# A change to a kernel

A Trainium2 kernel in raw Bass. Each change is traced through the code before it is run; then its result is given, and at the end why.

## The inputs

From the reference program:

~~~python
kernel_name = 'mk_macaron_d1_jaxref_r8_57dfd8'
~~~

The reference program's inputs, by name, type and shape:

~~~text
L0_attn_hidden_states: float32 [4, 1024, 128]
L0_attn_Wq: float32 [128, 128]
L0_attn_bq: float32 [128]
L0_attn_Wk: float32 [128, 128]
L0_attn_bk: float32 [128]
L0_attn_Wv: float32 [128, 128]
L0_attn_bv: float32 [128]
L0_attn_Wo: float32 [128, 128]
L0_attn_bo: float32 [128]
L0_ffn_gate_w: float32 [8, 128]
L0_ffn_w_gate: float32 [8, 512, 128]
L0_ffn_w_up: float32 [8, 512, 128]
L0_ffn_w_down: float32 [8, 128, 512]
~~~

## The kernel

This version passes the check below. Parts that the changes do not touch are left out, as marked.

~~~python
import numpy as np
import concourse.bass as bass
from concourse import mybir
from concourse.alu_op_type import AluOpType as ALU
from contextlib import ExitStack
F32 = mybir.dt.float32
BF16 = mybir.dt.bfloat16
I32 = mybir.dt.int32
ACT = mybir.ActivationFunctionType
AX = mybir.AxisListType
B, N, D = 4, 1024, 128
E, I = 8, 512
CAP = N // E * 2
H, HD = 16, 8
P = 128
CH = N // P
T = B * CH
IC = I // P
SH = CAP // P
HB = 2
HT = HB * CH
ROWS_H = HB * E
EPS = 1e-5
SCALE = float(HD) ** -0.5
G = 4
NQ = B * G
ROUNDS = 10
NF = 11 + ROUNDS
NIT = 4 * E
RUN = 2 * E
EARLY = 12
TURN = 46
ROWS = 51
LD = 16 * 19
# ... lines 35 to 48 left out
    for i, key in enumerate([("p", 2, 0), ("p", 2, 1)] + [("f", 2, n) for n in range(5, NF)]):
# ... lines 50 to 66 left out
    window = {(0, 20): ("T", 0), (0, 21): ("T", 1), (0, 26): ("T", 2), (0, 27): ("T", 3), (1, 2): ("m",)}
    for u, at in ((4, 22), (5, 28), (6, 36), (7, 40)):
        for i in range(4):
            window[divmod(at + i, 32)] = ("PR", u, i)
    win = {window[at]: i for i, at in enumerate(sorted(window))}
    return place, late, side, behind, ring, m, window, win
def program(nc, t, x1, out, zd, qk, vp, md, ud):
    ctx = ExitStack()
    with ctx:
        def sb(name, shape, dt):
            return ctx.enter_context(nc.sbuf_tensor(name, shape, dt))
        def pb(name, shape, dt=F32):
            return ctx.enter_context(nc.psum_tensor(name, shape, dt))
        def sem(name):
            return ctx.enter_context(nc.semaphore(name))
        place, late, side, behind, ring, RINGS, window, win = tables()
        X = sb("X", [P, T, D], F32)
# ... lines 84 to 86 left out
        Z = sb("Z", [P, HT, D], F32)
        ZT = sb("ZT", [P, HT * P], F32)
# ... lines 89 to 148 left out
        cos = sb("cos", [P, N], F32)
        sin = sb("sin", [P, N], F32)
        wq = sb("wq", [P, 2, D], F32)
        wqT = sb("wqT", [P, 2, D], F32)
        wr = sb("wr", [P, 2, D], F32)
        bq = sb("bq", [P, 2], F32)
        br = sb("br", [P, 2], F32)
        wv = sb("wv", [P, D], F32)
        bvc = sb("bvc", [P, 1], F32)
# ... lines 158 to 169 left out
        U = [sb(f"U{i}", [P, N], F32) for i in range(3)]
# ... lines 171 to 175 left out
        mT = sb("mT", [96, P], BF16)
        scr = sb("scr", [P, 4, N], F32)
        num, den = scr[:, 0:2, :], scr[:, 2:4, :]
        xt = Pt[:, 0, 0, :].rearrange("p (i n) -> p i n", i=2)
        ye = Pt[:, 0, 1, :].rearrange("p (k d) -> p k d", d=D)
        ye = [ye[:, 0:4, :], ye[:, 4:8, :]]
        sg = Pt[:, 1, 0, :].rearrange("p (i n) -> p i n", i=2)
        hid = [Pt[:, 2 + i, :, :].rearrange("p a (b n) -> p (a b) n", b=2) for i in range(2)]
        pS = pb("pS", [P, 3, 512])
        pA = [pb(f"pA{i}", [P, 2, 512]) for i in range(2)]
        pO = pb("pO", [P, 512])
        pG = [pS[:, 0, :], pS[:, 1, :]]
        pU = [pS[:, 2, :], pO[:, :]]
        pI, pT = pA[0][:, 0, :], pA[0][:, 1, :]
        sidebank, pY = pA[1][:, 0, :], pA[1][:, 1, :]
# ... lines 191 to 215 left out
        s_w = [sem(f"w{i}") for i in range(2)]
        s_xtr = sem("xtr")
        s_xt = sem("xt")
        s_gate = sem("gate")
        s_up = sem("up")
        s_silu = sem("silu")
        s_hid = sem("hid")
        s_down = sem("down")
        s_held = sem("held")
        s_ye = sem("ye")
        s_scat = [sem(f"scat{b}") for b in range(B)]
        s_bvb = sem("bvb")
        s_wr = sem("wr")
        s_win = sem("win")
        s_winr = sem("winr")
        s_v = sem("v")
        s_vs = sem("vs")
        s_vst = sem("vst")
        s_mul = sem("mul")
        s_roped = sem("roped")
        s_hi = sem("hi")
        s_rest = sem("rest")
        s_mid = sem("mid")
        s_parts = sem("parts")
        s_partst = [sem(f"partst{i}") for i in range(2)]
        s_ld = [sem(f"ld{i}") for i in range(3)]
        s_pO = sem("pO")
        s_pool = sem("pool")
        s_A = sem("A")
        s_Ar = sem("Ar")
        s_mp = sem("mp")
        s_mx = sem("mx")
        s_rows = sem("rows")
        s_mt = sem("mt")
        s_mT = sem("mT")
        s_md = sem("md")
        s_mrow = [sem(f"mrow{i}") for i in range(3)]
        s_S = sem("S")
# ... lines 254 to 261 left out
        def by_batch(a):
            return a.rearrange("(b c p) d -> b p c d", c=CH, p=P)
        def bank_of_use(key):
            return pA[ring[key] % 2][:, 0, :] if key in ring else sidebank
        def written(key):
            return (s_A, ring[key] + 1) if key in ring else (s_side, side[key] + 1)
        def was_read(key):
            return (s_Ar, ring[key] + 3) if key in ring else (s_room, side[key] + 1)
        def signal_read(key):
            return s_Ar if key in ring else s_room
        def tiles(i):
            return slice(i % B * CH, (i % B + 1) * CH)
        def turned(i):
            b, g = i % B, 2 * (i % 2) + 1
            if i // B == 1:
                return (s_side, side["s", 1 + g] + 1) if b < 2 else (s_win, win["T", g] + 1)
            return written(("f", i // 2 if i < B else i // 2 - 2, g))
        def batches(j):
            h = j // E % 2
            return 2 * h, 2 * h + 1
        def adds_before(j):
            return 256 * (j // RUN) + 32 * (j % E)
        def bank_of(k, n):
            return (65 * k + n + (n >= TURN)) % 3
        block = ctx.enter_context(nc.Block())
        @block.sync
        def _(sp):
            x_in, x2_out = by_batch(t["x"]), by_batch(out)
            x1_in, zd_out = [[by_batch(a)[b] for a in halves_of for b in range(HB)] for halves_of in (x1, zd)]
            def load_x(b, a):
                sp.dma_start(X[:, b * CH:(b + 1) * CH, :], a[b]).then_inc(s_x[b], 16)
            def load_weights(j):
                if j >= 2:
                    sp.wait_ge(s_down, j - 1)
                e, p = j % E, j % 2
                sp.dma_start(wg[p][:, :], t["w_gate"][e]).then_inc(s_w[p], 16)
                sp.dma_start(wu[p][:, :], t["w_up"][e]).then_inc(s_w[p], 16)
                sp.dma_start(wd[p][:, :, :], t["w_down"][e].rearrange("(i p) d -> p i d", p=P)).then_inc(s_w[p], 16)
            def store_z(i):
                sp.wait_ge(s_zlo, i + 1)
                sp.wait_ge(s_zhi, i + 1)
                sp.dma_start(zd_out[i % B], Z[:, i % 2 * CH:(i % 2 + 1) * CH, :]).then_inc(s_zst, 16)
# ... lines 304 to 326 left out
            def store_parts(u):
                b, op = u // 2, u % 2
                sp.wait_ge(s_parts, u + 1)
                for g in range(G):
                    for r in range(2):
                        sp.dma_start(qk[op, b * G + g, r].rearrange("k p n -> p k n"),
                                     parts[32 * g + 16 * r:32 * g + 16 * r + 16, u % 2, :, :]).then_inc(s_partst[u % 2], 16)
            def store_values(b):
                if b < 2:
                    sp.wait_ge(*was_read(("s", 10 * b + 14)))
                else:
                    sp.wait_ge(s_vs, 2 * b - 2)
                sp.dma_start(vp[b * G:(b + 1) * G].rearrange("g p f -> p g f"),
                             vst.rearrange("p g c h k -> p g (c h k)")).then_inc(s_vst, 16)
            def load(q):
# ... lines 342 to 360 left out
                sp.dma_start(Vst[k][:, :, :, :].rearrange("p c h k -> p (c h k)"), vp[q]).then_inc(s_ld[k], 16)
            def maxima(q):
                k = q % 3
                sp.wait_ge(s_mT, q + 1)
                sp.dma_start(md, mT[:, :]).then_inc(s_md, 16)
                sp.wait_ge(s_md, 16 * q + 16)
                for r in range(2):
                    sp.dma_start(Qst[k][64 * r + 48:64 * r + ROWS, :, :],
                                 md.rearrange("(j r t c) n -> r t j (c n)", j=2, r=2, t=3)[r]).then_inc(s_mrow[k], 16)
            def store(q):
                k = q % 3
                sp.wait_ge(s_U, 2 * q + 3)
                for kind in range(2):
                    for h in range(4):
                        rows = slice(32 * h + 8 * kind, 32 * h + 8 * kind + 8)
                        sp.dma_start(ud[kind, q, h], U[k][rows, :]).then_inc(s_ust[k], 16)
            def load_results(b):
                end = min(G * (b + 1), NQ - 1)
                for k in range(3):
                    sp.wait_ge(s_ust[k], 16 + 128 * len(range(k, end, 3)))
                if b >= 2:
                    sp.wait_ge(*written(("p", b - 2, 1)))
                for a, kind in ((num, 0), (den, 1)):
                    sp.dma_start(a[0:32 * (end - G * b), b % 2, :],
                                 ud[kind, b * G:end].rearrange("q h d n -> (q h d) n")).then_inc(s_nd[b % 2], 16)
            def last_group(half):
                cols = slice(half * 512, (half + 1) * 512)
                sp.wait_ge(s_U, 2 * NQ + half)
                for a, kind in ((num, 0), (den, 1)):
                    for h in range(4):
                        sp.dma_start(a[96 + 8 * h:104 + 8 * h, 1, cols],
                                     U[(NQ - 1) % 3][32 * h + 8 * kind:32 * h + 8 * kind + 8, cols]).then_inc(s_nd[1 - half], 16)
            def write_out(b):
                sp.wait_ge(*was_read(("p", b, 1)))
                sp.dma_start(x2_out[b], X[:, b * CH:(b + 1) * CH, :]).then_inc(s_out[b], 16)
# ... lines 396 to 425 left out
            for q in range(1, NQ):
# ... lines 427 to 432 left out
                if q + 1 < NQ:
                    maxima(q + 1)
                if q in (5, 9, 13):
                    load_results(q // 4 - 1)
# ... lines 437 to 451 left out
        def _(pool):
            GP = nc.gpsimd
            GP.memset(ones[:, :], 1.0).then_inc(s_fill, 1)
            GP.memset(halves[:, :, :], 0.5).then_inc(s_fill, 1)
            rows = [(vst, 1.0), (onesm[:, :, :], 1.0)]
            for i in range(2):
                rows += [(Kst[i][64 * r + 32:64 * r + 64, :, :], -1.0) for r in range(2)]
            for n, (a, value) in enumerate(rows):
                GP.memset(a, value).then_inc(s_rows, 1)
                pool.wait_ge(s_rows, n + 1)
            def gather(j):
                p = j % 2
                if j % E == 0:
                    pool.wait_ge(s_zst, 32 * (j // E + 1))
                pool.wait_ge(s_idx, j + 1)
                if j >= 2:
                    pool.wait_ge(s_xtr, j - 1)
                pool.sem_inc(s_held, 1)
                for k in range(HB * SH):
                    pool.indirect_dma_start(
                        xg[p][:, k, :], None, zd[j // E % 2], bass.IndirectOffsetOnAxis(idx[j % 4][:, k:k + 1], 0)
                    ).then_inc(s_gath[p], 16)
            def scatter(j):
                acc = x1[j // E] if j < RUN else out
                rows = idxo if j >= NIT - E else idx
                if j == 0:
                    pool.wait_ge(s_copy, 32)
                pool.wait_ge(s_ye, j + 1)
                for b in batches(j):
                    if j >= RUN and j % E == 0:
                        pool.wait_ge(s_out[b], 16)
                    if adds_before(j):
                        pool.wait_ge(s_scat[b], adds_before(j))
                pool.sem_inc(s_held, 1)
                for k in range(HB * SH):
                    pool.indirect_dma_start(
                        acc, bass.IndirectOffsetOnAxis(rows[j % 4][:, k:k + 1], 0),
                        ye[j % 2][:, k, :], None, compute_op=ALU.add
                    ).then_inc(s_scat[batches(j)[k // SH]], 16)
            def gains(hh):
# ... lines 492 to 497 left out
                n = 6 * hh
                GP.tensor_tensor(half[:, :, :], affc[:, :, :], halves[:, :, :], ALU.mult).then_inc(s_vals, 1)
                pool.wait_ge(s_vals, n + 1)
                GP.tensor_copy(v[:, :, 2], flat(half)).then_inc(s_vals, 1)
                pool.wait_ge(s_vals, n + 2)
                GP.tensor_tensor(flat(res[0]), flat(half), v[:, :, 2], ALU.subtract).then_inc(s_vals, 1)
                pool.wait_ge(s_vals, n + 3)
                GP.tensor_copy(v[:, :, 3], flat(res[0])).then_inc(s_vals, 1)
                pool.wait_ge(s_vals, n + 4)
                GP.tensor_tensor(flat(res[1]), flat(res[0]), v[:, :, 3], ALU.subtract).then_inc(s_vals, 1)
                pool.wait_ge(s_vals, n + 5)
                GP.tensor_copy(v[:, :, 4], flat(res[1])).then_inc(s_vals, 1)
            def rest(u):
                pool.wait_ge(s_hi, u + 1)
                GP.tensor_tensor(scr[:, 2 + u % 2, :], scr[:, u % 2, :], parts[:, u % 2, 0, :], ALU.subtract).then_inc(s_rest, 1)
            def lowest(u):
                pool.wait_ge(s_mid, u + 1)
                GP.tensor_tensor(parts[:, u % 2, 2, :], scr[:, 2 + u % 2, :], parts[:, u % 2, 1, :], ALU.subtract).then_inc(s_parts, 1)
            def products(u):
                pool.wait_ge(s_winr, win["PR", u, 1] + 1)
                GP.tensor_tensor(scr[:, u % 2, :], scr[:, u % 2, :], cos[:, :], ALU.mult).then_inc(s_mul, 1)
                pool.wait_ge(s_winr, win["PR", u, 3] + 1)
                GP.tensor_tensor(scr[:, 2 + u % 2, :], scr[:, 2 + u % 2, :], sin[:, :], ALU.mult).then_inc(s_mul, 1)
            def maxima(q):
                pool.wait_ge(s_mx, q + 1)
                pool.wait_ge(s_mt, q + 1)
                GP.tensor_tensor(mparts[:, :, 0, :], mx[:, :, :], onesm[:, :, :], ALU.mult).then_inc(s_pool, 1)
                pool.wait_ge(s_pool, 3 * q + 1)
                GP.tensor_tensor(mres[:, :, :], mx[:, :, :], mparts[:, :, 0, :], ALU.subtract).then_inc(s_pool, 1)
                pool.wait_ge(s_pool, 3 * q + 2)
                GP.tensor_tensor(mparts[:, :, 1, :], mres[:, :, :], onesm[:, :, :], ALU.mult).then_inc(s_pool, 1)
                pool.wait_ge(s_pool, 3 * q + 3)
                GP.tensor_tensor(mparts[:, :, 2, :], mres[:, :, :], mparts[:, :, 1, :], ALU.subtract).then_inc(s_mp, 1)
            def add_bias(b):
                pool.wait_ge(s_zhi, B + b + 1)
                for n in range(b * CH, (b + 1) * CH):
                    last = GP.tensor_tensor(X[:, n, :], X[:, n, :], bo[:, :], ALU.add)
                last.then_inc(s_xb, 1)
            def normalise(i):
                pool.wait_ge(s_shift, i + 1)
                pool.wait_ge(*turned(i - 2))
                pool.wait_ge(s_zst, 64)
                for n in range(CH):
                    r = i % B * CH + n
                    last = GP.tensor_scalar(Z[:, i % 2 * CH + n, :], X[:, r, :], mv[:, r, 0:1], rstd[:, r:r + 1],
                                            ALU.subtract, ALU.mult)
                    if n == CH // 2 - 1:
                        last.then_inc(s_zlo, 1)
                last.then_inc(s_zhi, 1)
# ... lines 547 to 549 left out
            gather(1)
            pool.wait_ge(s_aconst, 16 * 10)
            GP.tensor_tensor(bvb[:, :], ones[:, :], bvc[:, 0:1].to_broadcast([P, D]), ALU.mult).then_inc(s_bvb, 1)
            for it in range(RUN):
                if 13 <= it:
                    lowest(it - 13)
                if it in (12, 13):
                    rest(it - 12)
                if it:
                    scatter(it - 1)
                if it + 2 < RUN:
                    gather(it + 2)
                if it == 2:
                    gains(1)
                if it in (14, 15):
                    rest(it - 12)
            scatter(RUN - 1)
            lowest(3)
            products(4)
            products(5)
            maxima(0)
            rest(4)
            lowest(4)
            products(6)
            rest(5)
            lowest(5)
            products(7)
            rest(6)
            lowest(6)
            pool.wait_ge(s_vst, 16 * B)
            pool.wait_ge(s_parts, 7)
            for r in range(2):
                GP.memset(Kst[2][64 * r + 32:64 * r + 64, :, :], -1.0).then_inc(s_rows, 1)
                pool.wait_ge(s_rows, 7 + r)
            rest(7)
            lowest(7)
            pool.wait_ge(s_wr, 1)
            for q in range(1, NQ):
                maxima(q)
                if q <= B:
                    add_bias(q - 1)
                if q == 13:
                    normalise(8)
                    normalise(9)
                if q == 14:
# ... lines 595 to 608 left out
        def _(act):
            S = nc.scalar
            def deviation(i):
                act.wait_ge(s_ve, i + 1)
                S.activation(sd[:, tiles(i)], veps[:, tiles(i)], ACT.Sqrt).then_inc(s_sd, 1)
            def normalise(i, first=0):
                act.wait_ge(s_shift, i + 1)
                if i >= 2:
                    act.wait_ge(*turned(i - 2))
                    if i in (2, 3, 4, 5, 10, 11):
                        act.wait_ge(s_zst, 32 * min(i // 2, 3))
                for n in range(first, CH):
                    r = i % B * CH + n
                    last = S.activation(Z[:, i % 2 * CH + n, :], X[:, r, :], ACT.Identity, bias=shift[:, r:r + 1], scale=rstd[:, r:r + 1])
                    if n == CH // 2 - 1:
                        last.then_inc(s_zlo, 1)
                last.then_inc(s_zhi, 1)
            def front(hh, n):
                key = ("f", hh, n)
                if n < 4:
                    act.wait_ge(*written(key))
                    S.activation(ZT[:, n * 512:(n + 1) * 512], sidebank, ACT.Copy).then_inc(s_room, 1)
                elif n == 4:
                    act.wait_ge(*was_read(key))
                    S.activation(lexp[:, :, :], lsub[:, :, :], ACT.Exp).then_inc(s_lexp, 1)
                elif n < 7:
                    act.wait_ge(*written(key))
                    S.activation(affT[:, (n - 5) * 512:(n - 4) * 512], sidebank, ACT.Copy).then_inc(s_room, 1)
            def values_out(u, bank):
                if u % 2 == 0 and u >= 2:
                    act.wait_ge(s_vst, 16 * (u // 2))
                if u == 0:
                    act.wait_ge(s_rows, 1)
                for g in range(G):
                    last = S.activation(vst[:, g, 4 * (u % 2):4 * (u % 2) + 4, :, 0:8],
                                        bank.rearrange("p (k g h d) -> p g k h d", k=4, g=4, h=4)[:, g], ACT.Copy)
                return last
            def high(u):
                act.wait_ge(s_roped, u + 1)
                if u >= 2:
                    act.wait_ge(s_partst[u % 2], 128 * (u // 2))
                S.activation(parts[:, u % 2, 0, :], scr[:, u % 2, :], ACT.Copy).then_inc(s_hi, 1)
            def middle(u):
                act.wait_ge(s_rest, u + 1)
                S.activation(parts[:, u % 2, 1, :], scr[:, 2 + u % 2, :], ACT.Copy).then_inc(s_mid, 1)
            def setup(m):
                key = ("s", m)
                if 1 <= m < 5:
                    act.wait_ge(*written(key))
                    S.activation(ZT[:, (m - 1) * 512:m * 512], sidebank, ACT.Copy).then_inc(s_room, 1)
                elif m >= 5 and (m - 5) % 5 == 4:
                    u = (m - 5) // 5
                    act.wait_ge(*written(key))
                    values_out(u, sidebank).then_inc(s_room, 1)
                    high(u)
            def between(it, k):
                key = place.get((it, k))
                if key and key[0] == "f":
                    front(key[1], key[2])
# ... lines 668 to 695 left out
            def turn_tokens(j):
                act.wait_ge(s_xtr, j + 1)
                if j >= 2:
                    act.wait_ge(s_up, 4 * (j - 1))
                S.activation(xt[:, j % 2, :], pT, ACT.Copy).then_inc(s_xt, 1)
# ... lines 701 to 714 left out
                        if not last:
                            turn_tokens(it + 1)
                        between(it, 3)
                between(it, 4)
            deviation(0)
            normalise(0, 4)
            deviation(1)
            normalise(1, 4)
            for n in range(8):
                front(0, n)
            act.wait_ge(s_lexp, 1)
            S.activation(warm[:, :], sd[:, 0:8], ACT.Silu)
            turn_tokens(0)
            for it in range(RUN):
                expert(it)
            middle(3)
            def window_use(key):
                act.wait_ge(s_win, win[key] + 1)
                return pS[:, win[key] % 3, :]
            def turned_half(g):
                S.activation(ZT[:, g * 512:(g + 1) * 512], window_use(("T", g)), ACT.Copy).then_inc(s_winr, 1)
            def projected(u, i):
                if i == 0:
                    act.wait_ge(s_rest, u - 1)
                if i == 2:
                    act.wait_ge(s_parts, u - 1)
                bias = (bq, br)[i // 2]
                S.activation(scr[:, 2 * (i // 2) + u % 2, i % 2 * 512:(i % 2 + 1) * 512], window_use(("PR", u, i)), ACT.Identity,
                             bias=bias[:, u % 2:u % 2 + 1]).then_inc(s_winr, 1)
            def value_rows(u):
                act.wait_ge(s_v, u - 3)
                values_out(u, pO[:, :]).then_inc(s_vs, 1)
            deviation(6)
            deviation(7)
            act.wait_ge(s_sd, 8)
            S.activation(warm[:, :], sd[:, 0:8], ACT.Exp)
            normalise(6)
            turned_half(0)
            turned_half(1)
            normalise(7)
            for i in range(4):
                projected(4, i)
            value_rows(4)
            turned_half(2)
            turned_half(3)
            for i in range(4):
                projected(5, i)
            value_rows(5)
            high(4)
            act.wait_ge(s_mt, 2)
            S.activation(mT[:, :], window_use(("m",))[0:96, 0:64].bitcast(BF16), ACT.Copy).then_inc(s_mT, 1)
            act.wait_ge(s_mT, 1)
            act.nop().then_inc(s_winr, 1)
            projected(6, 0)
            projected(6, 1)
            middle(4)
            projected(6, 2)
            projected(6, 3)
            value_rows(6)
            high(5)
            projected(7, 0)
            projected(7, 1)
            middle(5)
            projected(7, 2)
            projected(7, 3)
            value_rows(7)
            act.nop().then_inc(s_exp, 2)
            for k in range(3):
                act.nop().then_inc(s_ust[k], 16)
            act.nop().then_inc(s_U, 1)
            def result(q, half):
                k = q % 3
                act.wait_ge(s_pv, 16 * q + 8 * half + 12)
                act.wait_ge(s_ust[k], 128 * (q // 3) + 16)
                S.activation(U[k][:, half * 512:(half + 1) * 512], pO[:, :], ACT.Copy).then_inc(s_U, 1)
            def group(q):
                k = q % 3
                for s in range(16):
                    for j in range(2):
                        act.wait_ge(s_S, 32 * q + 2 * s + j + 1)
                        act.wait_ge(s_pv, 16 * q + s + 1)
                        for r in range(2):
                            S.activation(Pt[:, s % 4, j, r * 512:(r + 1) * 512], pS[:, bank_of(k, 4 * s + 2 * j + r), :], ACT.Exp,
                                         scale=SCALE).then_inc(s_exp, 1)
                        if j and s == 1 and q:
# ... lines 800 to 802 left out
                        if 4 * s + 2 * j + 2 == TURN and q + 1 < NQ:
                            act.wait_ge(s_mt, q + 3)
                            act.wait_ge(s_md, 16 * q + 16)
                            S.activation(mT[:, :], pS[0:96, (65 * k + TURN) % 3, 0:64].bitcast(BF16), ACT.Copy).then_inc(s_mT, 1)
                    if q == 0 and s == 1:
                        high(6)
# ... lines 809 to 831 left out
        def _(pe):
            M = nc.tensor
            done = [0]
            def open_bank(key):
                if key in ring:
                    pe.wait_ge(s_Ar, ring[key] + 1)
                else:
                    assert side[key] == done[0], key
                    done[0] += 1
                    if side[key]:
                        pe.wait_ge(s_room, side[key])
                return bank_of_use(key), written(key)[0]
# ... lines 844 to 879 left out
            def project(op, w, a, bank):
                return M.matmul(bank, w[:, op, :], ZT[:, a * 512:(a + 1) * 512], start=True, stop=True)
            def project_values(u, bank):
                b, op = u // 2, u % 2
                for k in range(4):
                    c = b % 2 * CH + 4 * op + k
                    last = M.matmul(bank[:, k * D:(k + 1) * D], ZT[:, c * P:(c + 1) * P], wv[:, :], start=True, stop=True)
                return last
# ... lines 888 to 909 left out
            def project_out(b, g):
                bank, sem = open_bank(("p", b, g))
                pe.wait_ge(s_ctx, b + 1 if b < 3 else b + 1 + g)
                for k in range(4):
                    last = M.matmul(bank[:, k * D:(k + 1) * D], num[:, b % 2, (4 * g + k) * P:(4 * g + k + 1) * P], wo[:, :],
                                    start=True, stop=True)
                last.then_inc(sem, 1)
            def use(key):
                if key[0] == "f":
                    front(key[1], key[2])
                elif key[0] == "s":
                    setup(key[1])
                else:
                    project_out(key[1], key[2])
            def between(it, k):
                if (it, k) in place:
                    use(place[it, k])
            def compact(j):
                if j:
                    pe.wait_ge(s_idx, j)
                for b in range(HB):
                    pe.wait_ge(s_onehot, 2 * j + b + 1)
                    for s in range(SH):
                        for c in range(CH):
                            last = M.matmul(pI[:, (b * SH + s) * 5:(b * SH + s + 1) * 5],
                                            onehot[:, b, c, s * P:(s + 1) * P], valsE[:, c * HB + b, :],
                                            start=(c == 0), stop=(c == CH - 1))
                last.then_inc(s_comp, 1)
            def turn_tokens(j):
                pe.wait_ge(s_gath[j % 2], 64 * (j // 2 + 1))
                if j:
                    pe.wait_ge(s_xt, j)
                for k in range(4):
                    last = M.transpose(pT[:, k * P:(k + 1) * P], xg[j % 2][:, k, :], ident[:, :])
                last.then_inc(s_xtr, 1)
            def gate_up(it, u):
                p, n = it % 2, 4 * it + u
                if u == 0:
                    pe.wait_ge(s_xt, it + 1)
                    pe.wait_ge(s_w[p], 48 * (it // 2 + 1))
                if n >= 2:
                    pe.wait_ge(s_hid, n - 1)
                M.matmul(pG[u % 2], wg[p][:, u * P:(u + 1) * P], xt[:, p, :], start=True, stop=True).then_inc(s_gate, 1)
                M.matmul(pU[u % 2], wu[p][:, u * P:(u + 1) * P], xt[:, p, :], start=True, stop=True).then_inc(s_up, 1)
            def down(j, ks):
                p = j % 2
                if ks[0] == 0:
                    pe.wait_ge(s_hid, 4 * j + 4)
                    if j:
                        pe.wait_ge(s_ye, j)
                for k in ks:
                    for i in range(IC):
                        last = M.matmul(pY[:, k * D:(k + 1) * D], hid[p][:, i, k * P:(k + 1) * P], wd[p][:, i, :],
                                        start=(i == 0), stop=(i == IC - 1))
                if ks[-1] == 3:
                    last.then_inc(s_down, 1)
# ... lines 966 to 999 left out
            def piece(q, a):
                k, j, c, half = q % 3, a // 16, (a // 2) % 8, a % 2
                pe.wait_ge(s_Ar, ring[q, a] + 1)
                for r in range(2):
                    last = M.matmul(pA[ring[q, a] % 2][:, r, :], Qst[k][64 * r:64 * r + 48, j, c * P:(c + 1) * P],
                                    Kst[k][64 * r:64 * r + 48, j, half * 512:(half + 1) * 512], start=True, stop=True)
                last.then_inc(s_A, 1)
                if (q, a) in behind:
                    use(behind[q, a])
            def turn_maxima(q, bank):
                pe.wait_ge(s_mp, q)
                return M.transpose(pS[0:96, bank, 0:64].bitcast(BF16), mparts[:, :, :, :].rearrange("p h t c -> p (h t c)"),
                                   identb[:, :])
            def window_use(key):
                n = win[key]
                if n >= 3:
                    pe.wait_ge(s_winr, n - 2)
                bank = pS[:, n % 3, :]
                if key[0] == "T":
                    g = key[1]
                    pe.wait_ge((s_zlo, s_zhi)[g % 2], 7 + g // 2)
                    for k in range(4):
                        last = M.transpose(bank[:, k * P:(k + 1) * P], Z[:, 4 * g + k, :], ident[:, :])
                elif key[0] == "PR":
                    u, i = key[1:]
                    b, op = u // 2, u % 2
                    if i == 0:
                        pe.wait_ge(s_winr, win["T", 2 * (b - 2) + 1] + 1)
                    last = project(op, (wq, wr)[i // 2], 2 * (b - 2) + i % 2, bank)
                else:
                    pe.wait_ge(s_mp, 1)
                    last = turn_maxima(1, n % 3)
                    last.then_inc(s_mt, 1)
                    pe.nop().then_inc(s_win, 1)
                    return
                last.then_inc(s_win, 1)
                if key[0] == "PR" and key[2] == 3:
                    u = key[1]
                    if u > 4:
                        pe.wait_ge(s_vs, u - 4)
                    project_values(u, pO[:, :]).then_inc(s_v, 1)
# ... lines 1041 to 1047 left out
            for a in range(32 + EARLY):
# ... lines 1049 to 1052 left out
                if (q, a % 32) in window:
                    window_use(window[q, a % 32])
            pe.wait_ge(s_winr, len(win))
            pe.wait_ge(s_vs, 4)
            pe.wait_ge(s_pO, 1)
# ... lines 1058 to 1117 left out
        def _(dve):
            V = nc.vector
            chain = [0]
            def mark(ins):
                chain[0] += 1
                ins.then_inc(s_dve, 1)
                return chain[0]
            def link(ins):
                dve.wait_ge(s_dve, mark(ins))
            def moments(i):
# ... lines 1128 to 1139 left out
                link(last)
                V.tensor_scalar(veps[:, tiles(i)], mv[:, tiles(i), 1], EPS, None, ALU.add).then_inc(s_ve, 1)
            def scale_and_shift(i):
                dve.wait_ge(s_sd, i + 1)
                link(V.reciprocal(rstd[:, tiles(i)], sd[:, tiles(i)]))
                V.scalar_tensor_tensor(shift[:, tiles(i)], mv[:, tiles(i), 0], -1.0, rstd[:, tiles(i)], ALU.mult, ALU.mult).then_inc(s_shift, 1)
            def compare(r, candidate):
                scan = mark(V.tensor_scalar(ge[:, :], affT[:, :], candidate.bitcast(F32), None, ALU.is_ge, ALU.add,
                                            accum_out=count[:, :]))
                if r:
                    link(V.tensor_tensor(thr[:, :], thr[:, :], step[:, :], ALU.bitwise_or))
                dve.wait_ge(s_dve, scan)
                V.tensor_scalar(passed[:, :], count[:, :], float(CAP), None, ALU.is_ge).then_inc(s_cnt, 1)
                if r + 1 < ROUNDS:
                    link(V.tensor_tensor(thrlow[:, :], thr[:, :], digits[:, r + 1:r + 2], ALU.bitwise_or))
            def front(hh, n):
# ... lines 1156 to 1176 left out
                elif n < 8 + ROUNDS:
                    r = n - 8
                    V.tensor_scalar(step[:, :], bank[:, 0:1], float(1 << (3 * (ROUNDS - 1 - r))), None, ALU.mult).then_inc(signal_read(key), 1)
                    dve.wait_ge(*was_read(key))
                    if r + 1 < ROUNDS:
                        link(V.tensor_tensor(cand[:, :], thrlow[:, :], step[:, :], ALU.bitwise_or))
                        compare(r + 1, cand[:, :])
                    else:
                        link(V.tensor_tensor(thr[:, :], thr[:, :], step[:, :], ALU.bitwise_or))
                        at = thr[:, :].bitcast(F32)
                        V.tensor_scalar(gt[:, :], affE[:, :], at, None, ALU.is_gt, ALU.add, accum_out=cgt[:, :])
                        V.tensor_scalar(eq[:, :], affE[:, :], at, None, ALU.is_equal, ALU.add, accum_out=ceq[:, :]).then_inc(s_cnt, 1)
                elif n == 8 + ROUNDS:
                    V.tensor_scalar(need[:, :], bank[:, 0:1], -1.0, float(CAP), ALU.mult, ALU.add)
# ... lines 1191 to 1196 left out
                elif n == 9 + ROUNDS:
                    V.tensor_copy(seloff[:, :], bank[:, 0:1]).then_inc(signal_read(key), 1)
                    dve.wait_ge(*was_read(key))
                    link(V.tensor_tensor_scan(rank[:, :], ones[:, :], sel[:, :], seloff[:, :], ALU.mult, ALU.add))
                    V.tensor_tensor(slotp[:, :], rank[:, :], sel[:, :], ALU.mult).then_inc(s_slotp, 1)
                else:
                    V.tensor_scalar(slotT[hh % 2][:, :, :].rearrange("p t e -> p (t e)"), bank[:, 0:P], -1.0, None,
                                    ALU.add).then_inc(signal_read(key), 1)
                    dve.wait_ge(*was_read(key))
            def affinities(hh):
# ... lines 1207 to 1210 left out
                for b in range(HB):
                    ts = slice(b * CH, (b + 1) * CH)
                    last = V.tensor_tensor(aff[:, :, :, b * E:(b + 1) * E],
                                           lexp[:, ts, :].unsqueeze(2).to_broadcast([P, CH, 8, E]),
                                           lrec[:, ts].unsqueeze(2).unsqueeze(3).to_broadcast([P, CH, 8, E]), ALU.mult)
                last.then_inc(s_aff, 1)
                for b in range(HB):
                    ts = slice(b * CH, (b + 1) * CH)
                    last = V.tensor_tensor(affc[:, :, b * E:(b + 1) * E], lexp[:, ts, :],
                                           lrec[:, ts].unsqueeze(2).to_broadcast([P, CH, E]), ALU.mult)
                last.then_inc(s_affc, 1)
            def expert_values(j):
                hh = j // E
                dve.wait_ge(s_vals, 6 * (hh + 1))
                V.tensor_copy(slotE[:, :], slotT[hh % 2][:, :, j % E])
                link(V.tensor_copy(valsE[:, :, :], vals[hh % 2][:, :, j % E, :]))
            def onehots(quarter):
                b = quarter // 2
                for c in range(4 * (quarter % 2), 4 * (quarter % 2) + 4):
                    last = V.tensor_scalar(onehot[:, b, c, :], slots[:, :], slotE[:, c * HB + b:c * HB + b + 1], None, ALU.is_equal)
                if quarter % 2:
                    last.then_inc(s_onehot, 1)
            def pick(j):
                r = j % 4
                dve.wait_ge(s_comp, j + 1)
                if j >= 4:
                    for b in batches(j - 4):
                        dve.wait_ge(s_scat[b], adds_before(j - 4) + 32)
                link(V.tensor_copy(picked[r][:, :, :], pI[:, 0:5 * HB * SH].rearrange("p (k f) -> p k f", f=5)))
                V.tensor_tensor(idx[r][:, :], picked[r][:, :, 0], picked[r][:, :, 1], ALU.add).then_inc(s_idx, 1)
                if j >= NIT - E:
                    V.scalar_tensor_tensor(idxo[r][:, :], picked[r][:, :, 0], float(HB * N), picked[r][:, :, 1], ALU.add, ALU.add)
                link(V.tensor_tensor(gsum[:, :], picked[r][:, :, 2], picked[r][:, :, 3], ALU.add))
                link(V.tensor_tensor(gain[r][:, :], gsum[:, :], picked[r][:, :, 4], ALU.add))
            def outputs(j):
                dve.wait_ge(s_down, j + 1)
                if j >= 2:
                    for b in batches(j - 2):
                        dve.wait_ge(s_scat[b], adds_before(j - 2) + 32)
                for k in range(HB * SH):
                    last = V.tensor_scalar(ye[j % 2][:, k, :], pY[:, k * D:(k + 1) * D], gain[j % 4][:, k:k + 1], None, ALU.mult)
                last.then_inc(s_ye, 1)
            def hidden(it, u):
                n = 4 * it + u
                dve.wait_ge(s_silu, n + 1)
                dve.wait_ge(s_up, n + 1)
                if u == 0 and it >= 2:
                    dve.wait_ge(s_down, it - 1)
                V.tensor_tensor(hid[it % 2][:, u, :], sg[:, u % 2, :], pU[u % 2], ALU.mult).then_inc(s_hid, 1)
            def setup(m):
                key = ("s", m)
                if m == 0:
                    dve.wait_ge(*written(key))
                    V.tensor_copy(wr[:, :, :].rearrange("p o d -> p (o d)"), sidebank[:, 0:2 * D])
                    V.tensor_copy(br[:, :], sidebank[:, 256:258])
                    V.tensor_tensor(bo[:, :], bo[:, :], sidebank[:, 384:512], ALU.add).then_inc(s_room, 1)
                    dve.wait_ge(*was_read(key))
                    dve.nop().then_inc(s_wr, 1)
                if m < 5 or (m - 5) % 5 == 4:
                    return
                u, i = divmod(m - 5, 5)
                op, a = u % 2, i % 2
                cols = slice(a * 512, (a + 1) * 512)
                dve.wait_ge(*written(key))
                if i == 0 and u >= 2:
                    dve.wait_ge(s_rest, u - 1)
                if i == 2 and u >= 2:
                    dve.wait_ge(s_parts, u - 1)
                bias, angle = ((bq, cos), (br, sin))[i // 2]
                V.scalar_tensor_tensor(scr[:, 2 * (i // 2) + u % 2, cols], sidebank, bias[:, op:op + 1], angle[:, cols],
                                       ALU.add, ALU.mult).then_inc(s_room, 1)
                if i == 3:
                    dve.wait_ge(*was_read(key))
                    add_products(u)
            def add_products(u):
                V.tensor_tensor(scr[:, u % 2, :], scr[:, u % 2, :], scr[:, 2 + u % 2, :], ALU.add).then_inc(s_roped, 1)
            def add_to_x(b, g):
                key = ("p", b, g)
                dve.wait_ge(*written(key))
                dve.wait_ge(s_xb, b + 1)
                xs = X[:, b * CH + 4 * g:b * CH + 4 * g + 4, :]
                V.tensor_tensor(xs, xs, bank_of_use(key).rearrange("p (k d) -> p k d", k=4), ALU.add).then_inc(signal_read(key), 1)
            def invert(b, n):
                cols = slice(n * P, (n + 1) * P)
                return V.reciprocal(den[:, b % 2, cols], den[:, b % 2, cols])
            def context(b, half):
                cols = slice(half * 512, (half + 1) * 512)
                V.tensor_tensor(num[:, b % 2, cols], num[:, b % 2, cols], den[:, b % 2, cols], ALU.mult).then_inc(s_ctx, 1)
            def use(key):
                if key[0] == "f":
                    front(key[1], key[2])
                elif key[0] == "s":
                    setup(key[1])
                else:
                    add_to_x(key[1], key[2])
            def between(it, k):
                key = place.get((it, k))
                if key:
                    use(key)
# ... lines 1310 to 1368 left out
            def all_onehots(j):
                expert_values(j)
                for quarter in range(4):
                    onehots(quarter)
            def first_experts(j):
                for n in (j, j + 1):
                    all_onehots(n)
                    pick(n)
                all_onehots(j + 2)
            moments(0)
            scale_and_shift(0)
            for n in range(4):
                last = V.tensor_scalar(Z[:, n, :], X[:, n, :], mv[:, n, 0:1], rstd[:, n:n + 1], ALU.subtract, ALU.mult)
            last.then_inc(s_zlo, 1)
            moments(1)
            scale_and_shift(1)
            for n in range(CH, CH + 4):
                last = V.tensor_scalar(Z[:, n, :], X[:, n, :], mv[:, n, 0:1], rstd[:, n:n + 1], ALU.subtract, ALU.mult)
            last.then_inc(s_zlo, 1)
            dve.wait_ge(s_fill, 2)
# ... lines 1389 to 1396 left out
            def piece(q, a):
                k, j, c, half = q % 3, a // 16, (a // 2) % 8, a % 2
                dve.wait_ge(s_A, ring[q, a] + 1)
                V.reduce_max(mx2[:, k, 2 * j:2 * j + 2, c, half], pA[ring[q, a] % 2][:, :, :], AX.X).then_inc(s_Ar, 1)
            def largest(q):
                dve.wait_ge(s_Ar, ring[q, 31] + 3)
                dve.wait_ge(s_mt, q + 1)
                V.tensor_tensor(mx[:, :, :], mx2[:, q % 3, :, :, 0], mx2[:, q % 3, :, :, 1], ALU.max).then_inc(s_mx, 1)
            def among(q, a):
                if (q, a) in behind:
                    use(behind[q, a])
                if (q, a) == (0, 12):
                    moments(6)
                if (q, a) == (0, 13):
                    moments(7)
                if (q, a) == (0, 16):
                    scale_and_shift(6)
                    scale_and_shift(7)
                at = {(0, 30): 4, (1, 3): 5, (1, 13): 6, (1, 18): 7}.get((q, a))
                if at:
                    dve.wait_ge(s_mul, 2 * (at - 3))
                    add_products(at)
                if (q, a) == (1, 11):
                    dve.wait_ge(s_vs, 4)
                    V.memset(pO[:, :], 0.0).then_inc(s_pO, 1)
                if q in (7, 11, 15):
                    b = q // 4 - 1
                    if 12 <= a < 20:
                        if a == 12:
                            dve.wait_ge(s_nd[b % 2], 32 * (b // 2 + 1))
                        inverted[0] = mark(invert(b, a - 12))
                    if a == 21:
                        dve.wait_ge(s_dve, inverted[0])
                        V.tensor_tensor(num[:, b % 2, 0:512], num[:, b % 2, 0:512], den[:, b % 2, 0:512], ALU.mult)
                    if a == 23:
                        context(b, 1)
                if (q, a) == (8, 2):
                    moments(8)
                if (q, a) == (12, 2):
                    moments(9)
# ... lines 1437 to 1443 left out
            for q in range(NQ):
# ... lines 1445 to 1447 left out
                largest(q)
            for at in sorted(late):
                use(late[at])
                if late[at] == ("p", 2, 1):
                    moments(10)
            first_experts(RUN)
# ... lines 1454 to 1456 left out
def constants():
# ... lines 1458 to 1465 left out
    n = np.arange(N)
    angle = np.stack([n // 256, n % 256 // 16, n % 16]).astype(np.float32)
    shape = (H // 4, 2, HD, 2, N)
    cos, sin, turn = np.ones(shape, np.float32), np.zeros(shape, np.float32), np.zeros((P, P), np.float32)
    for k in range(3):
        cos[:, :, 2 * k:2 * k + 2] = np.cos(angle[k])
        sin[:, :, 2 * k:2 * k + 2] = np.sin(angle[k])
    first = p[p // 2 % 2 == 0]
    turn[first + 2, first] = -1.0
    turn[first, first + 2] = 1.0
    return {
        "ident": np.eye(P, dtype=np.float32),
        "identb": np.eye(P, dtype=np.float32).astype(bf),
        "cos": cos.reshape(P, N),
        "sin": sin.reshape(P, N),
        "turn": turn,
        "same_row": same.astype(bf),
        "same_try": (same & (eighth < 7)[:, None]).astype(bf),
        "earlier": (same & (eighth[:, None] < eighth[None, :])).astype(bf),
        "slots": np.tile(np.arange(CAP), (P, 1)).astype(bf),
# ... lines 1486 to 1488 left out
def by_dim(a):
    return np.moveaxis(a.reshape(*a.shape[:-1], H // 4, 2, 2, HD), -3, -1).reshape(a.shape)
def kernel(**inputs):
# ... lines 1492 to 1510 left out
    t = {n: nc.dram_tensor(f"{n}_dram", a.shape, mybir.dt.from_np(a.dtype), kind="ExternalInput").ap()
         for n, a in arrays.items()}
    out = nc.dram_tensor("out_dram", (B * N, D), F32, kind="ExternalOutput").ap()
    def scratch(name, shape, dt=F32):
        return nc.dram_tensor(name, shape, dt).ap()
# ... lines 1516 to 1521 left out
~~~

## The check

Each version is built for the chip and then run in the instruction-level simulator with its race detector on. The run must end, and the outputs must be finite and agree with the reference within bounds. A version can fail by a data race, a semaphore race, a deadlock, NaN or inf, wrong values, a read of memory that it has not written, or a refusal by the build. The simulator fills memory that was never written with NaN and refuses most reads of bytes that still belong to an earlier tile. The race detector takes semaphore waits and drains, with what follows from them, as order. Queue order serves between TensorE's matmuls and transposes, except in the row-tile case below; on another engine it does not order a compute instruction's write after an earlier compute instruction's read, whatever the distance. It also counts as data races, when nothing orders them, two engines on one PSUM bank and 32-partition quadrant, reads included; two matmuls from different row tiles of one tiling mode into one bank and quadrant; and two Pool instructions in which different Q7 cores both read or both write the same 16 partitions, the cores being counted from each operand's start partition. A wait on an engine's compute instruction covers its earlier compute instructions. Most reads of SBUF or PSUM bytes last written under another tensor's name are refused, padding included.

## Change 1, to the kernel above

~~~diff
--- before.py
+++ after.py
@@ -231,7 +231,6 @@
         s_v = sem("v")
         s_vs = sem("vs")
         s_vst = sem("vst")
-        s_mul = sem("mul")
         s_roped = sem("roped")
         s_hi = sem("hi")
         s_rest = sem("rest")
@@ -513,11 +512,6 @@
             def lowest(u):
                 pool.wait_ge(s_mid, u + 1)
                 GP.tensor_tensor(parts[:, u % 2, 2, :], scr[:, 2 + u % 2, :], parts[:, u % 2, 1, :], ALU.subtract).then_inc(s_parts, 1)
-            def products(u):
-                pool.wait_ge(s_winr, win["PR", u, 1] + 1)
-                GP.tensor_tensor(scr[:, u % 2, :], scr[:, u % 2, :], cos[:, :], ALU.mult).then_inc(s_mul, 1)
-                pool.wait_ge(s_winr, win["PR", u, 3] + 1)
-                GP.tensor_tensor(scr[:, 2 + u % 2, :], scr[:, 2 + u % 2, :], sin[:, :], ALU.mult).then_inc(s_mul, 1)
             def maxima(q):
                 pool.wait_ge(s_mx, q + 1)
                 pool.wait_ge(s_mt, q + 1)
@@ -565,15 +559,11 @@
                     rest(it - 12)
             scatter(RUN - 1)
             lowest(3)
-            products(4)
-            products(5)
-            maxima(0)
             rest(4)
             lowest(4)
-            products(6)
+            maxima(0)
             rest(5)
             lowest(5)
-            products(7)
             rest(6)
             lowest(6)
             pool.wait_ge(s_vst, 16 * B)
@@ -730,17 +720,11 @@
             middle(3)
             def window_use(key):
                 act.wait_ge(s_win, win[key] + 1)
+                if win[key]:
+                    act.wait_ge(s_winr, win[key])
                 return pS[:, win[key] % 3, :]
             def turned_half(g):
                 S.activation(ZT[:, g * 512:(g + 1) * 512], window_use(("T", g)), ACT.Copy).then_inc(s_winr, 1)
-            def projected(u, i):
-                if i == 0:
-                    act.wait_ge(s_rest, u - 1)
-                if i == 2:
-                    act.wait_ge(s_parts, u - 1)
-                bias = (bq, br)[i // 2]
-                S.activation(scr[:, 2 * (i // 2) + u % 2, i % 2 * 512:(i % 2 + 1) * 512], window_use(("PR", u, i)), ACT.Identity,
-                             bias=bias[:, u % 2:u % 2 + 1]).then_inc(s_winr, 1)
             def value_rows(u):
                 act.wait_ge(s_v, u - 3)
                 values_out(u, pO[:, :]).then_inc(s_vs, 1)
@@ -752,31 +736,19 @@
             turned_half(0)
             turned_half(1)
             normalise(7)
-            for i in range(4):
-                projected(4, i)
             value_rows(4)
             turned_half(2)
             turned_half(3)
-            for i in range(4):
-                projected(5, i)
             value_rows(5)
             high(4)
             act.wait_ge(s_mt, 2)
             S.activation(mT[:, :], window_use(("m",))[0:96, 0:64].bitcast(BF16), ACT.Copy).then_inc(s_mT, 1)
             act.wait_ge(s_mT, 1)
             act.nop().then_inc(s_winr, 1)
-            projected(6, 0)
-            projected(6, 1)
             middle(4)
-            projected(6, 2)
-            projected(6, 3)
             value_rows(6)
             high(5)
-            projected(7, 0)
-            projected(7, 1)
             middle(5)
-            projected(7, 2)
-            projected(7, 3)
             value_rows(7)
             act.nop().then_inc(s_exp, 2)
             for k in range(3):
@@ -1282,6 +1254,21 @@
                 if i == 3:
                     dve.wait_ge(*was_read(key))
                     add_products(u)
+            def projected(key, u, i):
+                op, a, n = u % 2, i % 2, win[key, u, i]
+                cols = slice(a * 512, (a + 1) * 512)
+                dve.wait_ge(s_win, n + 1)
+                dve.wait_ge(s_winr, n)
+                if i == 0:
+                    dve.wait_ge(s_rest, u - 1)
+                if i == 2:
+                    dve.wait_ge(s_parts, u - 1)
+                bias, angle = ((bq, cos), (br, sin))[i // 2]
+                V.scalar_tensor_tensor(scr[:, 2 * (i // 2) + u % 2, cols], pS[:, n % 3, :], bias[:, op:op + 1],
+                                       angle[:, cols], ALU.add, ALU.mult).then_inc(s_winr, 1)
+                if i == 3:
+                    dve.wait_ge(s_winr, n + 1)
+                    add_products(u)
             def add_products(u):
                 V.tensor_tensor(scr[:, u % 2, :], scr[:, u % 2, :], scr[:, 2 + u % 2, :], ALU.add).then_inc(s_roped, 1)
             def add_to_x(b, g):
@@ -1412,10 +1399,8 @@
                 if (q, a) == (0, 16):
                     scale_and_shift(6)
                     scale_and_shift(7)
-                at = {(0, 30): 4, (1, 3): 5, (1, 13): 6, (1, 18): 7}.get((q, a))
-                if at:
-                    dve.wait_ge(s_mul, 2 * (at - 3))
-                    add_products(at)
+                if window.get((q, a), ("",))[0] == "PR":
+                    projected(*window[q, a])
                 if (q, a) == (1, 11):
                     dve.wait_ge(s_vs, 4)
                     V.memset(pO[:, :], 0.0).then_inc(s_pO, 1)
~~~

### Trace

1. The diff, hunk by hunk.
 - Semaphore `s_mul` goes.
 - Pool `products(u)` goes (it wrote `scr` from `cos`/`sin`, waited on `s_winr`, incremented `s_mul`).
 - Pool's sequence after `scatter(RUN - 1)` loses its four `products` calls, and `maxima(0)` moves from before `rest(4)` to after `lowest(4)`.
 - ACT `window_use` gains `act.wait_ge(s_winr, win[key])`; ACT `projected` and its calls for u = 4..7 go.
 - DVE gains `projected(key, u, i)`: it reads `pS[:, n % 3, :]`, `bq`/`br` and `cos`/`sin`, writes `scr`, increments `s_winr`, and after i = 3 runs `add_products(u)`.
 - DVE `among` replaces the timed `add_products` by `projected(*window[q, a])`.

2. Window numbers. The printed dictionary sorts to T0 = 0, T1 = 1, PR4 = 2..5 at (0,22)..(0,25), T2 = 6, T3 = 7, PR5 = 8..11 at (0,28)..(0,31), m = 12 at (1,2), PR6 = 13..16 at (1,4)..(1,7), PR7 = 17..20 at (1,8)..(1,11). That is 21 entries, and PE ends with `pe.wait_ge(s_winr, len(win))`, 21. The increments are now T0..T3 and m on ACT (5) and sixteen on DVE: 21 again.

3. `s_winr` now has two incrementing engines. Can a wait be met by the wrong increment? The reader of n first waits for `s_winr` >= n, on ACT (`act.wait_ge(s_winr, win[key])`) and on DVE (`dve.wait_ge(s_winr, n)`). T1 waits for 1, PR4,0 for 2, T2 for 6, PR5,0 for 8, PR6,0 for 13. For m, the increment is on a nop after `act.wait_ge(s_mT, 1)`, itself behind the wait for 12. The count therefore rises in window order, and PE's `s_winr >= n - 2` means window n - 3, the previous user of bank n % 3, was read.

4. The new operands. `projected(*window[q, a])` passes ("PR", u, i), so `win[key, u, i]` is a valid lookup. `V.scalar_tensor_tensor` takes one PSUM tensor (`pS`), one SBUF tensor and a `[P, 1]` scalar, with an SBUF output. The Trainium skill's PSUM page allows at most one PSUM tensor input for a VectorE instruction, and there is one here. The existing `setup` uses the same form with `sidebank`.

5. Overwriting `scr`. For u = 4, i = 0 the wait is `s_rest` >= 3, so `rest(2)` has read `scr[:, 0]`; `rest(2)` itself waited `s_hi` >= 3, so `high(2)` has read it too. For i = 2 the wait is `s_parts` >= 3, so `lowest(2)` has read `scr[:, 2]`, and it follows `middle(2)` through `s_mid`. For u = 6 the waits become `s_rest` >= 5 and `s_parts` >= 5. The add in `add_products` follows `dve.wait_ge(s_winr, n + 1)`, which the i = 3 write supplies and which covers the earlier three. These are ordered.

6. First trips for progress. PE at (0,22) issues PR4,0 after `s_winr` >= 2; ACT gives that with `turned_half(0)` and `turned_half(1)`, which depend on `normalise(6)` and so on `scale_and_shift(6)` at DVE (0,16), earlier than (0,22). DVE at (0,22)..(0,25) reads 2..5, and PE then runs `project_values(4)`. ACT runs `value_rows(4)`, then T2 and T3, raising `s_winr` to 8. DVE reads 8..11 at (0,28)..(0,31); `s_parts` >= 4 for PR5,2 comes from Pool `lowest(3)`, which follows `middle(3)`, placed before the window on ACT. This stretch moves.

7. Next stretch on ACT: `value_rows(5)`, `high(4)`, `act.wait_ge(s_mt, 2)`, the `mT` copy, the nop, then `middle(4)`. `high(4)` needs `s_roped` >= 5, given by `add_products(4)` at (0,25). It raises `s_hi` to 5, and Pool's `rest(4)` runs, raising `s_rest` to 5.

8. Pool now reads `rest(4)`, `lowest(4)`, `maxima(0)`. Can `lowest(4)` finish before `maxima(0)`? It opens with `pool.wait_ge(s_mid, u + 1)`, that is 5. The only printed increment of `s_mid` is in `middle(u)`; `middle(0)`..`middle(3)` make 4, and the fifth is `middle(4)` on ACT.

9. What does `middle(4)` stand behind? On ACT's queue it follows `act.wait_ge(s_mt, 2)` and `window_use(("m",))`, which waits for `s_win` >= 13. Both come from PE's m entry at (1,2): `pe.wait_ge(s_mp, 1)`, then `turn_maxima(1, n % 3)` with `last.then_inc(s_mt, 1)`, then `pe.nop().then_inc(s_win, 1)`.

10. What raises `s_mp`? The printed increment is the last line of Pool's `maxima(q)`, `.then_inc(s_mp, 1)`. The first is `maxima(0)`, which now sits after `lowest(4)` on Pool's queue. The chain closes: Pool `lowest(4)` waits for ACT `middle(4)`, ACT waits for PE's m, PE waits for `s_mp` >= 1, and that lies behind `lowest(4)` on Pool.

11. Could an unseen line break the circle with a starting increment of `s_mp`, `s_mt` or `s_mid`? `s_mt` does start one ahead, as `maxima(0)` waits for 1 with no turn yet made; the m turn gives 2, and `group(0)` waits for 3 after the next turn. An early `s_mp` would let the m turn read `mparts` before `maxima(0)` wrote it, since `pe.wait_ge(s_mp, 1)` is its only printed guard. An early `s_mid` would likewise let `lowest(u)` run before `middle(u)` wrote part 1. The counts used by the waits fit no head start in either. The left-out parts of `setup`, `expert` and the block openings cannot be quoted here.

12. In the old order `maxima(0)` preceded `rest(4)` and `lowest(4)`, and needed only `s_mx` >= 1 and `s_mt` >= 1. DVE's `largest(0)` supplied the former after (0,31), so the m turn could run before `middle(4)`. The move, not the shift of the projections to DVE, makes the circle.

13. The remaining queues. DVE `largest(0)` still runs, but DVE later stops at (1,3) or (1,4), since PE sits at (1,2) and `s_win` stays at 12. SP's `store_parts(4)` needs `s_parts` >= 5, which `lowest(4)` never gives. No other engine can release Pool.

14. Weighing. Steps 3 to 6 leave the new DVE reads and `scr` writes ordered, so no earlier race is apparent. The circle of steps 8 to 10 holds on every schedule, being made of queue order and semaphore waits. The forecast is a deadlock: Pool in `lowest(4)`, ACT at `s_mt` >= 2 and PE at `s_mp` >= 1, each waiting on the next.

Verdict before the run: it deadlocks (chance of passing: 3 in 100).

### Result

The version deadlocked.

~~~text
DeadlockException: Deadlock detected!
simulate(): machine quiescent with 8 timeline(s) still parked — deadlock:
  Core 0: ACT waits for PE, PE waits for PL, PL waits for ACT.
  Core 0: ACT is stuck at I-2639 (EventSemaphore, just before kernel.py:745): mt (Sem168) is 1 and must be >= 2. PE I-6770 (Matmult, kernel.py:983) would add 1, but comes 1 instruction after I-6769, where PE is stuck; 15 more instructions would add to it.
  Core 0: PE is stuck at I-6769 (EventSemaphore, just before kernel.py:983): mp (Sem165) is 0 and must be >= 1. PL I-1457 (TensorTensor, kernel.py:524) would add 1, but comes 5 instructions after I-1448, where PL is stuck; 15 more instructions would add to it.
  Core 0: PL is stuck at I-1448 (TensorTensor, kernel.py:514): mid (Sem154) is 4 and must be >= 5. ACT I-2644 (Activation, kernel.py:643) would add 1, but comes 3 instructions after I-2639, where ACT is stuck; 3 more instructions would add to it.
  Core 0: SP is stuck at I-253 (DMACopy, kernel.py:364): mT (Sem169) is 0 and must be >= 1. ACT I-2640 (Activation, kernel.py:745) would add 1, but comes 1 instruction after I-2639, where ACT is stuck; 15 more instructions would add to it.
  Core 0: DVE is stuck at I-15055 (TensorReduce, kernel.py:1387): A (Sem163) is 35 and must be >= 36. PE I-6774 (Matmult, kernel.py:976) would add 1, but comes 4 instructions after I-6769, where PE is stuck; 485 more instructions would add to it.
~~~

## Trying a fix

Step 10 found it: ACT I-2639 (`s_mt` 1, needs 2), PE I-6769 (`s_mp` 0, needs 1) and Pool I-1448 (`s_mid` 4, needs 5). Only Pool's order can yield: `maxima(0)` must precede `lowest(4)`, while `rest(4)` may stay first.

~~~diff
--- before.py
+++ after.py
@@ -561,6 +561,6 @@
             lowest(3)
             rest(4)
+            maxima(0)
             lowest(4)
-            maxima(0)
             rest(5)
             lowest(5)
~~~

`rest(4)` needs only `high(4)`, which stands before ACT's wait for `s_mt` >= 2; `maxima(0)` then feeds PE's turn, and `middle(4)` frees `lowest(4)`. The later waits of PR6 and PR7 on `s_rest` and `s_parts` appear to follow the same flow. The remaining risk is a race or stall in the new DVE projections from (1,4) on, which the deadlock kept from running; the `s_winr` ordering makes that unlikely. Chance of passing: 88 in 100.

The patched version passed the check.

The pass confirms that the swap opens the circle and that the DVE projections complete without a race; the patched version was not run on a chip. It adds no wait and keeps the projections on DVE, giving up only the place of `maxima(0)` behind `lowest(4)`. "Only Pool's order can yield" is false: on ACT, `middle(4)` could instead go before `act.wait_ge(s_mt, 2)`, a place no run tested.

## Why change 1 failed

The deciding rule lies in the code: an engine takes its printed instructions in order, so an increment cannot come from behind a wait that depends on it through other queues. Before the change, `maxima(0)` stood ahead of `lowest(4)` on Pool. A chip would hang too (not run): the Trainium skill's page on debugging hangs names an unsatisfiable set of semaphore waits as a usual cause.

The trace in hindsight. The forecast was right, by the right circle; steps 8 to 10 decided it. Step 12 is false in one phrase: `maxima(0)` "needed only `s_mx` >= 1 and `s_mt` >= 1". It also waits for `s_pool` at 1, 2 and 3, which its own instructions supply, and in the old queue it stood behind `products(5)`, whose last wait is `s_winr` >= 12. The finding does not rest on it.

Step 11 left open a head start in unseen lines; the printed values show none in `s_mp` or `s_mid`, and one in `s_mt`. Steps 3 to 6 are supported by the pass of the patched version, which keeps the DVE projections.

To carry over. When an instruction is moved on one engine's queue, follow every wait it now stands behind through the other engines, and check that none of those chains needs the moved instruction's own semaphore increment. Where it moved ahead of other instructions, check likewise that none of its own waits needs, through the other engines, an increment of those it passed.
